# Graph attention layer: normalised node projection, edge softmax, aggregation and residual

A Trainium2 kernel in raw Bass, and a series of changes to it. Each change is traced through the code, then its result is given.

The node stage takes 14 groups of seven 128-row blocks: the vector engine centres and scales each row, the tensor engine transposes and projects it, and the projected rows are stored to `table`. The edge stage takes groups of 16 tiles of 128 edges; sync loads edge attributes, gpsimd gathers source rows by index, and rings of three slots hold `eattr`, `gath` and `onehot`. In it the tensor engine transposes and multiplies into PSUM, the scalar engine copies out and takes exponentials, and the vector engine forms attention scores, segment maxima and weighted rows. One-hot matmuls in six batches sum each group's rows, and the vector engine adds the sums into `acc_b` one tile at a time. Most hand-overs between engines are semaphore counts of the group number, and a last stage divides by the softmax sums and adds the input.

## The inputs

The reference program's inputs, by name, type and shape:

~~~text
x: float32 [12500, 128]
src: int32 [200000]
dst: int32 [200000]
edge_attr_64: float32 [200000, 64]
L0_gnn_W_node: float32 [128, 128]
L0_gnn_W_edge: float32 [128, 64]
L0_gnn_a: float32 [4, 96]
~~~

## The kernel

This version passes the check below. Parts that the changes do not touch are left out, as marked.

~~~python
import concourse.bass as bass
from concourse import mybir
from contextlib import ExitStack
N_NODES, N_EDGES, NODE_DIM, EDGE_DIM = 12500, 200000, 128, 64
HEADS, HD = 4, 32
P = 128
N_BLOCKS = -(-N_NODES // P)
N_TILES = -(-N_EDGES // P)
TB = -(-(N_TILES + N_BLOCKS - 1) // P)
NS = TB * P
GS = 16
NG = NS // GS
RING = 3
HS = HEADS * GS
ROW = NODE_DIM + HEADS
HC = HD + 1
ACC = HEADS * HC
PAD_DST = 1 << 20
NODE_GROUP = 7
N_NODE_GROUPS = N_BLOCKS // NODE_GROUP
EPS = 1e-5
def gat_kernel(nc, x, src, dst, ea, w_node, w_edge, a, out):
    f32, bf16, i32 = mybir.dt.float32, mybir.dt.bfloat16, mybir.dt.int32
    ALU = mybir.AluOpType
    ACT = mybir.ActivationFunctionType
    X = mybir.AxisListType.X
    ds = bass.ds
    table = nc.dram_tensor("node_table", [N_BLOCKS * P, ROW], f32, kind="Internal").ap()
    ctx = ExitStack()
    with ctx:
        def sb(name, shape, dt):
            return ctx.enter_context(nc.sbuf_tensor(name, shape, dt))
        def pb(name, shape, dt=f32):
            return ctx.enter_context(nc.psum_tensor(name, shape, dt))
        def sem(name):
            return ctx.enter_context(nc.semaphore(name))
# ... lines 37 to 99 left out
        def v3(t, cols):
            return t.rearrange("p (a c) -> p a c", c=cols)
# ... lines 102 to 118 left out
        with ExitStack() as stage:
            def ssem(name):
                return stage.enter_context(nc.semaphore(name))
            def ssb(name, shape, dt):
                return stage.enter_context(nc.sbuf_tensor(name, shape, dt))
# ... lines 124 to 138 left out
            with nc.Block() as block:
                @block.sync
                def _(sp):
                    sp.dma_start(v3(i_dst, P), tiles(1)).then_inc(s_ints, 16)
                    sp.dma_start(v3(i_src, P), src.rearrange("(k q p) -> q k p", q=P, p=P)).then_inc(s_ints, 16)
                    sp.dma_start(v3(i_other, P), tiles(0)).then_inc(s_prev, 16)
                    sp.dma_start(wn[:, :], w_node).then_inc(s_w, 16)
                    for j in range(2):
                        sp.dma_start(we2[:, j, :], w_edge).then_inc(s_w, 16)
                    sp.wait_ge(s_amat0, 1)
                    for h in range(HEADS):
                        sp.dma_start(a_mat[h * HD:(h + 1) * HD, h:3 * HEADS:HEADS],
                                     a[h, :].rearrange("(s d) -> d s", s=3),
                                     allow_slow_non_contiguous=True).then_inc(s_a, 16)
                    sp.wait_ge(s_prev_free, 1)
                    sp.dma_start(v3(i_other, P), tiles(2)).then_inc(s_next, 16)
                @block.gpsimd
                def _(pool):
                    pool.memset(ident[:, :], 0.0).then_inc(s_id0, 1)
                    pool.wait_ge(s_id0, 1)
                    pool.affine_select(out=ident[:, :], in_=ident[:, :], compare_op=ALU.not_equal, fill=1.0,
                                       base=0, pattern=[[-1, P]], channel_multiplier=1).then_inc(s_id, 1)
                    for n, (view, pattern, base_, mult) in enumerate((
                            (i_iota, [[1, 2 * P]], 0, 0), (i_iota[:, 0:1], [[1, 1]], 0, 1),
                            (i_iota[:, 0:TB], [[P, TB]], 0, 1), (i_iota[:, 0:TB], [[P, TB]], 0, 0))):
                        if n:
                            pool.wait_ge(s_iota_free, n)
                        pool.iota(view, pattern=pattern, base=base_, channel_multiplier=mult).then_inc(s_iota, 1)
                    pool.wait_ge(s_iota_free, 4)
                    pool.iota(block_s[:, :].bitcast(i32), pattern=[[1, NS]], base=0, channel_multiplier=0).then_inc(s_iota, 1)
                    pool.wait_ge(s_iota_free, 5)
                    pool.iota(v3(block_s[:, :].bitcast(i32), P), pattern=[[P * P, TB], [1, P]], base=0,
                              channel_multiplier=P).then_inc(s_iota, 1)
                @block.vector
                def _(dve):
# ... lines 174 to 178 left out
                    V = nc.vector
# ... lines 180 to 271 left out
                def _(pe):
                    T = nc.tensor
# ... lines 274 to 293 left out
                    def bc(t):
                        return t.broadcast_to((P, P))
# ... lines 296 to 310 left out
        with ExitStack() as stage:
            def ssem(name):
                return stage.enter_context(nc.semaphore(name))
            def ssb(name, shape, dt):
                return stage.enter_context(nc.sbuf_tensor(name, shape, dt))
            W = NODE_GROUP
            WP = NODE_DIM + 2 * HEADS
            WD = W * NODE_DIM
            xg = gath_flat[:, 0:2 * WD].rearrange("p (q w d) -> p q w d", q=2, w=W)
            xc, sq, hn = (gath_flat[:, n * WD:(n + 1) * WD].rearrange("p (w d) -> p w d", w=W) for n in (2, 3, 4))
            hn_t = gath_flat[:, 5 * WD:6 * WD]
            rows = oh_flat[:, 0:2 * W * ROW].rearrange("p (q w r) -> p q w r", q=2, w=W)
            tres = oh_flat[:, 2 * W * ROW:2 * W * ROW + 2 * N_BLOCKS * HEADS].rearrange("p (a b) -> p a b", a=2)
            st = ssb("st", [P, 6, W], f32)
            names = ("sum mean centered squared varsum var std rstd hn hn_t_ps hn_t h_ps rows6 rows1 tgt").split()
            s = {n: ssem("node_" + n) for n in names}
# ... lines 327 to 329 left out
            tab_g = table.rearrange("(g i p) d -> g p i d", i=W, p=P)
            def bcw(t):
                return t.unsqueeze(2).broadcast_to((P, W, NODE_DIM))
            def h_bank(n):
                return bank[2 + n // 3][:, (n % 3) * WP:(n % 3 + 1) * WP]
            with nc.Block() as block:
                @block.sync
                def _(sp):
                    def load(g, q):
                        sp.dma_start(xg[:, q, :, :], x_g[g, :, :, :] if isinstance(g, int) else x_g[ds(g, 1), :, :, :].rearrange("g p i d -> (g p) i d")).then_inc(s_x[q], 16)
                    def store(g, q):
                        sp.dma_start(tab_g[g, :, :, :] if isinstance(g, int) else tab_g[ds(g, 1), :, :, :].rearrange("g p i d -> (g p) i d"), rows[:, q, :, :]).then_inc(s_rows[q], 16)
                    load(0, 0)
                    load(1, 1)
                    for g in range(N_NODE_GROUPS):
                        if g + 2 < N_NODE_GROUPS:
                            sp.wait_ge(s["centered"], g + 1)
                            load(g + 2, g % 2)
                        sp.wait_ge(s["rows1"], g + 1)
                        store(g, g % 2)
                    for q in range(2):
                        sp.wait_ge(s_rows[q], 16 * (N_NODE_GROUPS // 2))
                @block.vector
                def _(dve):
                    V = nc.vector
                    V.memset(acc[:, :], 0.0).then_inc(s_acc0, 1)
                    def evacuate(g, q):
                        dve.wait_ge(s["h_ps"], g + 1)
                        if g >= 2:
                            dve.wait_ge(s_rows[q], 16 * (g // 2))
                        for b in range(2):
                            last = V.tensor_copy(rows[:, q, 3 * b:3 * b + 3, :], v3(bank[2 + b][:, 0:3 * WP], WP)[:, :, 0:ROW])
                        last.then_inc(s["rows6"], 1)
                        V.tensor_copy(rows[:, q, 6, :], h_bank(6)[:, 0:ROW]).then_inc(s["rows1"], 1)
                        for b in range(2):
                            V.tensor_copy(tgt[:, g * W + 3 * b:g * W + 3 * b + 3, :], v3(bank[2 + b][:, 0:3 * WP], WP)[:, :, ROW:WP])
                        V.tensor_copy(tgt[:, g * W + 6, :], h_bank(6)[:, ROW:WP]).then_inc(s["tgt"], 1)
                    for g in range(N_NODE_GROUPS):
                        q = g % 2
                        dve.wait_ge(s_x[q], 16 * (g // 2 + 1))
                        V.reduce_sum(st[:, 0, :], xg[:, q, :, :], X).then_inc(s["sum"], 1)
                        dve.wait_ge(s["sum"], g + 1)
                        V.tensor_scalar(st[:, 1, :], st[:, 0, :], 1.0 / NODE_DIM, None, ALU.mult).then_inc(s["mean"], 1)
                        dve.wait_ge(s["mean"], g + 1)
                        V.tensor_tensor(xc[:, :, :], xg[:, q, :, :], bcw(st[:, 1, :]), ALU.subtract).then_inc(s["centered"], 1)
                        dve.wait_ge(s["squared"], g + 1)
                        V.reduce_sum(st[:, 2, :], sq[:, :, :], X).then_inc(s["varsum"], 1)
                        dve.wait_ge(s["varsum"], g + 1)
                        V.tensor_scalar(st[:, 3, :], st[:, 2, :], 1.0 / NODE_DIM, EPS, ALU.mult, ALU.add).then_inc(s["var"], 1)
                        dve.wait_ge(s["std"], g + 1)
                        V.reciprocal(st[:, 5, :], st[:, 4, :]).then_inc(s["rstd"], 1)
                        dve.wait_ge(s["rstd"], g + 1)
                        if g:
                            dve.wait_ge(s["hn_t_ps"], g)
                        V.tensor_tensor(hn[:, :, :], xc[:, :, :], bcw(st[:, 5, :]), ALU.mult).then_inc(s["hn"], 1)
                        if g:
                            evacuate(g - 1, 1 - q)
                    evacuate(N_NODE_GROUPS - 1, (N_NODE_GROUPS - 1) % 2)
                    dve.wait_ge(s["tgt"], N_NODE_GROUPS)
                    n = 0
                    full = tgt[:, :, :].rearrange("p b h -> p (b h)")
                    for i in range(3):
                        part = tgt_parts[:, i, :, :].rearrange("p b h -> p (b h)")
                        V.tensor_copy(part, full).then_inc(s_split, 1)
                        n += 1
                        dve.wait_ge(s_split, n)
                        if i < 2:
                            V.tensor_tensor(tres[:, i, :], full, part, ALU.subtract).then_inc(s_split, 1)
                            n += 1
                            dve.wait_ge(s_split, n)
                            full = tres[:, i, :]
                    dve.wait_ge(s_ttps, 1)
                    V.tensor_copy(tgt_t[0:N_BLOCKS, :, :], ps_oht[0:N_BLOCKS, 0:3 * HEADS, :]).then_inc(s_split, 1)
                @block.scalar
                def _(act):
                    S = nc.scalar
                    for g in range(N_NODE_GROUPS):
                        act.wait_ge(s["centered"], g + 1)
                        if g:
                            act.wait_ge(s["varsum"], g)
                        S.activation(sq[:, :, :], xc[:, :, :], ACT.Square).then_inc(s["squared"], 1)
                        act.wait_ge(s["var"], g + 1)
                        S.activation(st[:, 4, :], st[:, 3, :], ACT.Sqrt).then_inc(s["std"], 1)
                        act.wait_ge(s["hn_t_ps"], g + 1)
                        if g:
                            act.wait_ge(s["h_ps"], g)
                        S.activation(hn_t[:, 0:4 * P], bank[0][:, :], ACT.Relu)
                        S.activation(hn_t[:, 4 * P:], bank[1][:, 0:3 * P], ACT.Relu).then_inc(s["hn_t"], 1)
                @block.tensor
                def _(pe):
                    T = nc.tensor
                    for g in range(N_NODE_GROUPS):
                        pe.wait_ge(s["hn"], g + 1)
                        if g:
                            pe.wait_ge(s["hn_t"], g)
                        for n in range(W):
                            last = T.transpose(bank[n // 4][:, (n % 4) * P:(n % 4 + 1) * P], hn[:, n, :], ident[:, :])
                        last.then_inc(s["hn_t_ps"], 1)
                        pe.wait_ge(s["hn_t"], g + 1)
                        if g:
                            pe.wait_ge(s["tgt"], g)
                        for n in range(W):
                            last = T.matmul(h_bank(n), hn_t[:, n * P:(n + 1) * P], w_proj[:, :], start=True, stop=True)
                        last.then_inc(s["h_ps"], 1)
                    pe.wait_ge(s_split, 5)
                    for c in range(3 * HEADS):
                        last = T.transpose(ps_oht[0:N_BLOCKS, c, :], tgt_parts[:, c // HEADS, :, c % HEADS], ident_b[:, :])
                    last.then_inc(s_ttps, 1)
        E_BANK = bank[0:2]
        EDGE_BANK, ROW_BANK = bank[2], bank[3]
        SUM_BANK = bank[4:6]
# ... lines 441 to 449 left out
        with ExitStack() as stage:
            def ssem(name):
                return stage.enter_context(nc.semaphore(name))
# ... lines 453 to 459 left out
            def bsh(t):
                return t.unsqueeze(1).broadcast_to((t.shape[0], HEADS, GS))
            def flat(t):
                return t.rearrange("p h s -> p (h s)")
# ... lines 464 to 469 left out
            BATCHES = [list(range(t, min(t + 3, GS))) for t in range(0, GS, 3)]
            ENDS = [b[-1] for b in BATCHES]
            FRONT = RING + 2
            assert (NG - FRONT) % RING == 0
            with nc.Block() as block:
                @block.sync
                def _(sp):
                    def body(g, wait=True):
                        for part in range(GS // 8):
                            _, starts = nc.values_load_multi_w_load_instructions(
                                start_row[0:1, ds(g.n * GS + 8 * part, 8)], engines=[mybir.EngineType.SP], min_val=0,
                                max_val=(N_TILES - 1) * P, skip_runtime_bounds_check_because="tile numbers times 128")
                            if part == 0 and wait:
                                sp.wait_ge(s["eattr_ps"], g.n - (RING - 1))
                            for j in range(8):
                                sp.dma_start(eattr[:, g.slot, 8 * part + j, :], ea[ds(starts[j], P), :]).then_inc(s_ea[g.slot], 16)
                    for k in range(FRONT):
                        body(Group(k), wait=k >= RING)
                    with sp.Fori(0, (NG - FRONT) // RING) as i:
                        for k in range(RING):
                            body(Group(FRONT + k, i))
                @block.gpsimd
                def _(pool):
                    def body(g, wait=True):
                        pool.wait_ge(s["idx"], g.n + 1)
                        if wait:
                            pool.wait_ge(s["vals"], g.n - (RING - 1))
                        pool.sem_inc(s["pool_go"], 1)
                        for j in range(GS):
                            nc.gpsimd.indirect_dma_start(
                                out=gath[:, g.slot, j, :], out_offset=None, in_=table,
                                in_offset=bass.IndirectOffsetOnAxis(ap=idx[:, g.slot, j:j + 1], axis=0)).then_inc(s_g[g.slot], 16)
                    for k in range(FRONT):
                        body(Group(k), wait=k >= RING)
                    with pool.Fori(0, (NG - FRONT) // RING) as i:
                        for k in range(RING):
                            body(Group(FRONT + k, i))
                def iterations(eng, start, body, finish):
                    start(Group(0), Group(1))
                    body(Group(0), None, Group(1), Group(2))
                    body(Group(1), Group(0), Group(2), Group(3))
                    with eng.Fori(0, (NG - FRONT) // RING) as i:
                        for k in range(2, 2 + RING):
                            body(Group(k, i), Group(k - 1, i), Group(k + 1, i), Group(k + 2, i))
                    for k in range(NG - RING, NG):
                        body(Group(k), Group(k - 1), *(Group(k + n) if k + n < NG else None for n in (1, 2)))
                    finish(Group(NG - 1))
                @block.tensor
                def _(pe):
                    T = nc.tensor
                    def edge_transposes(g):
                        pe.wait_ge(s_ea[g.slot], (g.uses + 1) * (16 * GS))
                        for t in range(2):
                            if not g.first:
                                pe.wait_ge(s["z" if t == 0 else "rel_r"], g.n)
                            for j in range(4):
                                last = T.transpose(E_BANK[t][:, j * P:(j + 1) * P],
                                                   eattr[:, g.slot, 8 * t + 2 * j:8 * t + 2 * j + 2, :].rearrange("p a d -> p (a d)"), ident[:, :])
                        last.then_inc(s["eattr_ps"], 1)
                    def slot_targets(g):
                        pe.wait_ge(s["eattr_t0"], g.n + 1)
                        for c in range(3 * HEADS):
                            last = T.matmul(ps_tgt_slot[:, c * GS:(c + 1) * GS], tgt_t[0:N_BLOCKS, c, :],
                                            block_1h[0:N_BLOCKS, ds(g.n * GS, GS)], start=True, stop=True)
                        last.then_inc(s["tgt_slot_ps"], 1)
                    def edge_parts(g, t):
                        if t == 0 and not g.first:
                            pe.wait_ge(s["u"], g.n)
                        pe.wait_ge(s[f"eattr_t{t}"], g.n + 1)
                        for j in range(4):
                            c = 4 * t + j
                            last = T.matmul(ps_se_flat[:, 8 * c:8 * c + 8], eattr_t[:, t, j * P:(j + 1) * P], w_eatt[:, :],
                                            start=True, stop=True)
                        if t == 1:
                            last.then_inc(s["se_ps"], 1)
                    def onehot_transposes(g):
                        pe.wait_ge(s["onehot_b"], g.n + 1)
                        if not g.first:
# ... lines 548 to 550 left out
                        last.then_inc(s["oht_ps"], 1)
                    def target_parts(g):
                        pe.wait_ge(s["oht"], g.n + 1)
                        pe.wait_ge(s["tgt_slot"], g.n + 1)
                        for j in range(GS):
                            for part in range(3):
                                last = T.matmul(ps_te[:, HEADS * j:HEADS * (j + 1)], onehot_t[:, j, :],
                                                tgt_slot[:, HEADS * part:HEADS * (part + 1), j], start=(part == 0), stop=(part == 2))
                        last.then_inc(s["te_ps"], 1)
                    def to_rows(g):
                        pe.wait_ge(s["att"], g.n + 1)
                        pe.sem_inc(s["pe_go"], 1)
                        T.transpose(ps_att_r, flat(att[:, g.slot, :, :]), ident[:, :])
                        T.transpose(ps_rel_r, flat(relg[:, :, :]), ident[:, :]).then_inc(s["rowsT_ps"], 1)
                    def ends(g):
                        pe.wait_ge(s["rmax"], g.n + 1)
                        if not g.first:
                            pe.wait_ge(s["enm"], g.n)
                        pe.sem_inc(s["pe_go"], 1)
                        T.transpose(ps_lrow, rmax[:, P - 1:P], ident[0:HS, 0:HS])
                        T.transpose(ps_frow, rmax[:, 0:1], ident[0:HS, 0:HS]).then_inc(s["ends_ps"], 1)
                    def to_columns(g):
                        pe.wait_ge(s["drop"], g.n + 1)
                        T.matmul(ps_cols[:, 0:1], flat(cfirst[0:1, :, :]), ones[0:1, 0:1], start=True, stop=True)
                        T.matmul(ps_cols[:, 1:2], flat(clast[0:1, :, :]), ones[0:1, 0:1], start=True, stop=True)
                        T.matmul(ps_drop, ones[0:1, :], drop[0:1, :], start=True, stop=True).then_inc(s["cols_ps"], 1)
                    def maxima(g):
                        pe.wait_ge(s["mx"], g.n + 1)
                        pe.wait_ge(s["alpha_arg"], g.n + 1)
                        pe.sem_inc(s["pe_go"], 1)
                        T.transpose(ps_m, mx[:, :], ident[0:HS, 0:HS]).then_inc(s["m_ps"], 1)
                    def sums(g, batch):
                        if g is None:
                            return
                        if batch == 0:
                            pe.wait_ge(s["vals"], g.n + 1)
                        if batch >= 2:
                            pe.wait_ge(s["added"], g.n * GS + (ENDS[batch - 2] + 1))
                        elif not g.first:
                            pe.wait_ge(s["added"], g.n * GS + (ENDS[batch - 2] + 1 - GS))
                        for j in BATCHES[batch]:
                            last = T.matmul(SUM_BANK[batch % 2][:, (j % 3) * ACC:(j % 3 + 1) * ACC], onehot[:, g.slot, j, :],
                                            vals[:, j, :], start=True, stop=True)
                        last.then_inc(s["sum_ps"], 1)
                    def body(g, prev, nxt, second):
                        def ahead(step, *more):
                            if nxt:
                                step(nxt, *more)
                        sums(prev, 0)
                        sums(prev, 1)
                        ends(g)
                        ahead(edge_parts, 0)
                        sums(prev, 2)
                        ahead(edge_parts, 1)
                        to_columns(g)
                        ahead(onehot_transposes)
                        sums(prev, 3)
                        maxima(g)
                        sums(prev, 4)
                        ahead(target_parts)
                        sums(prev, 5)
                        ahead(to_rows)
                        if second:
                            edge_transposes(second)
                            slot_targets(second)
                    def start(g, second):
                        edge_transposes(g)
                        slot_targets(g)
                        onehot_transposes(g)
                        edge_parts(g, 0)
                        edge_parts(g, 1)
                        target_parts(g)
                        to_rows(g)
                        edge_transposes(second)
                        slot_targets(second)
                    iterations(pe, start, body, lambda g: [sums(g, b) for b in range(len(BATCHES))])
                @block.scalar
                def _(act):
                    S = nc.scalar
                    for k in range(RING):
                        S.copy(idx[:, k, :], src_s[:, k * GS:(k + 1) * GS]).then_inc(s["idx"], 1)
                    def edges_out(g):
                        act.wait_ge(s["eattr_ps"], g.n + 1)
                        if not g.first:
                            act.wait_ge(s["se_ps"], g.n)
                        for t in range(2):
                            S.copy(eattr_t[:, t, :], E_BANK[t][:, :]).then_inc(s[f"eattr_t{t}"], 1)
                        act.wait_ge(s["tgt_slot_ps"], g.n + 1)
                        if not g.first:
                            act.wait_ge(s["te_ps"], g.n)
                        S.copy(flat(tgt_slot[:, :, :]), ps_tgt_slot).then_inc(s["tgt_slot"], 1)
                    def onehot_cast(g):
                        act.wait_ge(s["onehot"], g.n + 1)
                        if not g.first:
                            act.wait_ge(s["oht_ps"], g.n)
                        S.copy(onehot_b[:, :, :], onehot[:, g.slot, :, :]).then_inc(s["onehot_b"], 1)
                    def onehot_out(g):
                        act.wait_ge(s["oht_ps"], g.n + 1)
                        S.copy(onehot_t[:, :, :], ps_oht[:, :, :]).then_inc(s["oht"], 1)
                    def rows_out(g):
                        act.wait_ge(s["rowsT_ps"], g.n + 1)
                        S.activation(att_r[:, g.slot, :], ps_att_r, ACT.Relu).then_inc(s["att_r"], 1)
                        S.copy(rel_r[:, g.slot, :], ps_rel_r).then_inc(s["rel_r"], 1)
                    def exponentials(g):
                        act.wait_ge(s["arg"], g.n + 1)
                        S.activation(ex[:, :, :], arg[:, :, :], ACT.Exp).then_inc(s["ex"], 1)
                        S.activation(flat(enm[:, :, :]), ps_m, ACT.Exp, scale=-1.0).then_inc(s["enm"], 1)
                        if not g.first:
                            act.wait_ge(s["scaled"], g.n)
                        S.activation(alpha[:, :], alpha_arg[:, :], ACT.Exp).then_inc(s["alpha"], 1)
                    def next_idx(g):
                        act.wait_ge(s_g[g.slot], (g.uses + 1) * (16 * GS))
                        S.copy(idx[:, g.slot, :], src_s[:, ds((g.n + RING) * GS, GS)]).then_inc(s["idx"], 1)
                    def body(g, prev, nxt, second):
                        if nxt:
                            onehot_cast(nxt)
                            onehot_out(nxt)
                        exponentials(g)
                        if nxt:
                            rows_out(nxt)
                        if second:
                            edges_out(second)
                        if not (isinstance(g.n, int) and g.n + RING >= NG):
                            next_idx(g)
                    def start(g, second):
                        for step in (edges_out, onehot_cast, onehot_out, rows_out):
                            step(g)
                        edges_out(second)
                    iterations(act, start, body, lambda g: None)
                @block.vector
                def _(dve):
                    V = nc.vector
                    n1 = HEADS * (GS + 1)
                    thru_v = thru[0:1, 0:n1].rearrange("p (h s) -> p h s", h=HEADS)
                    def slots(g):
                        return ds(g.n * GS, GS)
                    def load_blocks(g):
                        blocks = []
                        for part in range(GS // 8):
                            _, b = nc.values_load_multi_w_load_instructions(
                                block_row[0:1, ds(g.n * GS + 8 * part, 8)], engines=[mybir.EngineType.DVE], min_val=0,
                                max_val=N_BLOCKS, skip_runtime_bounds_check_because="clamped to N_BLOCKS in stage 1")
                            blocks += b
                        return blocks
                    def block_acc(b):
                        return acc_b[:, ds(b, 1), :].rearrange("p b c -> p (b c)")
                    def rescale(g, blocks):
# ... lines 698 to 700 left out
                        a_h = block_acc(blocks[0]).rearrange("p (h c) -> p h c", h=HEADS)
                        V.tensor_tensor(a_h, a_h, alpha[:, :].unsqueeze(2).broadcast_to((P, HEADS, HC)), ALU.mult).then_inc(s["scaled"], 1)
                    def add(g, blocks, j):
                        if j == 0:
                            dve.wait_ge(s["scaled"], g.n + 1)
                        else:
                            dve.wait_ge(s["added"], g.n * GS + j)
                        if j % 3 == 0:
                            dve.wait_ge(s["sum_ps"], g.n * len(BATCHES) + (j // 3 + 1))
                        a_blk = block_acc(blocks[j])
                        V.tensor_tensor(a_blk, a_blk, SUM_BANK[(j // 3) % 2][:, (j % 3) * ACC:(j % 3 + 1) * ACC], ALU.add).then_inc(s["added"], 1)
                    def group_keys(g):
                        if not g.first:
                            dve.wait_ge(s["rowsT_ps"], g.n)
                        V.tensor_copy(relg[:, :, :], bsh(rel_s[:, slots(g)])).then_inc(s["relg"], 1)
                    def make_onehot(g):
                        dve.wait_ge(s["relg"], g.n + 1)
                        V.tensor_tensor(onehot[:, g.slot, :, :], iota[:, 0:P].unsqueeze(1).broadcast_to((P, GS, P)),
                                        relg[:, 0, :].unsqueeze(2).broadcast_to((P, GS, P)), ALU.is_equal).then_inc(s["onehot"], 1)
                    def add_source(g):
                        dve.wait_ge(s["se_ps"], g.n + 1)
                        dve.wait_ge(s_g[g.slot], (g.uses + 1) * (16 * GS))
                        V.tensor_tensor(u[:, :, :], gath[:, g.slot, :, NODE_DIM:ROW].rearrange("p s h -> p h s"), ps_se, ALU.add).then_inc(s["u"], 1)
                    def add_target(g):
                        dve.wait_ge(s["u"], g.n + 1)
                        dve.wait_ge(s["te_ps"], g.n + 1)
                        V.tensor_tensor(z[:, :, :], u[:, :, :], ps_te.rearrange("p (s h) -> p h s", h=HEADS), ALU.add).then_inc(s["z"], 1)
                    def leaky(g):
                        dve.wait_ge(s["z"], g.n + 1)
                        V.scalar_tensor_tensor(out=flat(att[:, g.slot, :, :]), in0=flat(z[:, :, :]), scalar=0.2,
                                               in1=flat(z[:, :, :]), op0=ALU.mult, op1=ALU.max).then_inc(s["att"], 1)
                    def same_key(g):
                        dve.wait_ge(s["rel_r"], g.n + 1)
                        r = rel_r[:, g.slot, :]
                        V.tensor_tensor(same[:, 1:P], r[:, 1:P], r[:, 0:P - 1], ALU.is_equal).then_inc(s["same"], 1)
                    def run_max_forward(g):
                        dve.wait_ge(s["same"], g.n + 1)
                        V.tensor_tensor_scan(fmax[:, :], same[:, 0:P], att_r[:, g.slot, :], 0.0, ALU.mult, ALU.max).then_inc(s["fwd"], 1)
                    def run_max(g):
                        dve.wait_ge(s["fwd"], g.n + 1)
                        V.tensor_tensor_scan(rmax[:, ::-1], same[:, P:0:-1], fmax[:, ::-1], 0.0, ALU.mult, ALU.max).then_inc(s["rmax"], 1)
                    def thru_flags(g):
                        V.tensor_copy(thru_v[:, :, 1:GS + 1], bsh(thru_row[0:1, slots(g)])).then_inc(s["thru"], 1)
                    def end_values(g):
                        dve.wait_ge(s["ends_ps"], g.n + 1)
# ... lines 746 to 748 left out
                        V.tensor_tensor(fcont[:, :, 0:GS], ps_frow.rearrange("p (h s) -> p h s", h=HEADS), bsh(eq_row[0:1, slots(g)]),
                                        ALU.mult).then_inc(s["fcont"], 1)
                    def ends_forward(g):
                        dve.wait_ge(s["lmax"], g.n + 1)
# ... lines 753 to 767 left out
                    def carry_over(g):
                        dve.wait_ge(s["drop"], g.n + 1)
                        V.tensor_copy(lmax[:, :, 0:1], mrun[:, :, GS:GS + 1]).then_inc(s["carry"], 1)
                    def spread_ends(g):
                        dve.wait_ge(s["cols_ps"], g.n + 1)
                        r = rel_r[:, g.slot, :]
                        V.tensor_scalar(from_first[:, :], r, r[:, 0:1], ps_cols[:, 0:1], ALU.is_equal, ALU.mult).then_inc(s["from_first"], 1)
                        V.tensor_scalar(from_last[:, :], r, r[:, P - 1:P], ps_cols[:, 1:2], ALU.is_equal, ALU.mult).then_inc(s["from_last"], 1)
                    def alpha_argument(g):
                        if not g.first:
                            dve.wait_ge(s["alpha"], g.n)
                        V.tensor_scalar(alpha_arg[:, :], ps_drop, first_ind[:, ds(g.n, 1)], None, ALU.mult).then_inc(s["alpha_arg"], 1)
                    def max_first(g):
                        dve.wait_ge(s["from_first"], g.n + 1)
                        V.tensor_tensor(rm1[:, :], rmax[:, :], from_first[:, :], ALU.max).then_inc(s["rm1"], 1)
                    def max_last(g):
                        dve.wait_ge(s["rm1"], g.n + 1)
                        dve.wait_ge(s["from_last"], g.n + 1)
                        V.tensor_tensor(mx[:, :], rm1[:, :], from_last[:, :], ALU.max).then_inc(s["mx"], 1)
                    def exponent(g):
                        dve.wait_ge(s["m_ps"], g.n + 1)
                        V.tensor_tensor(flat(arg[:, :, :]), flat(att[:, g.slot, :, :]), ps_m, ALU.subtract).then_inc(s["arg"], 1)
                    vh = vals[:, :, :].rearrange("p s (h c) -> p s h c", h=HEADS)
                    def weighted_rows(g):
                        dve.wait_ge(s["ex"], g.n + 1)
                        if not g.first:
                            dve.wait_ge(s["sum_ps"], g.n * len(BATCHES))
                        V.tensor_tensor(vh[:, :, :, 0:HD], gath[:, g.slot, :, 0:NODE_DIM].rearrange("p s (h c) -> p s h c", h=HEADS),
                                        ex[:, :, :].rearrange("p h s -> p s h").unsqueeze(3).broadcast_to((P, GS, HEADS, HD)), ALU.mult).then_inc(s["vals_h"], 1)
                    def last_edges(g):
                        dve.wait_ge(s["enm"], g.n + 1)
                        V.tensor_tensor(lastex[:, :, :], enm[:, :, :], bsh(last_s[:, slots(g)]), ALU.mult).then_inc(s["lastex"], 1)
                    def weights(g):
                        dve.wait_ge(s["lastex"], g.n + 1)
                        dve.wait_ge(s["vals_h"], g.n + 1)
                        V.tensor_tensor(vh[:, :, :, HD], ex[:, :, :].rearrange("p h s -> p s h"), lastex[:, :, :].rearrange("p h s -> p s h"),
                                        ALU.add).then_inc(s["vals"], 1)
                    def body(g, prev, nxt, second):
                        if nxt:
                            group_keys(nxt)
                        same_key(g)
                        run_max_forward(g)
                        if nxt:
                            make_onehot(nxt)
                        run_max(g)
                        blocks = load_blocks(prev) if prev else None
                        left = list(range(GS)) if prev else []
                        def adds(n):
                            for _ in range(n):
                                if left:
                                    add(prev, blocks, left.pop(0))
                        if prev:
                            rescale(prev, blocks)
                        thru_flags(g)
                        adds(1)
                        end_values(g)
                        adds(1)
                        ends_forward(g)
                        adds(1)
                        ends_base(g)
                        adds(1)
                        ends_backward(g)
                        adds(1)
                        ends_out(g)
                        adds(2)
                        spread_ends(g)
                        alpha_argument(g)
                        max_first(g)
                        carry_over(g)
                        max_last(g)
                        adds(2)
                        exponent(g)
                        adds(3)
                        if nxt:
                            add_source(nxt)
                            adds(1)
                            add_target(nxt)
                            adds(1)
                            leaky(nxt)
                        adds(GS)
                        last_edges(g)
                        weighted_rows(g)
                        weights(g)
                    def start(g, second):
                        for step in (group_keys, make_onehot, add_source, add_target, leaky):
                            step(g)
                    def finish(g):
                        blocks = load_blocks(g)
                        rescale(g, blocks)
                        for j in range(GS):
                            add(g, blocks, j)
                    iterations(dve, start, body, finish)
        with ExitStack() as stage:
            def ssem(name):
                return stage.enter_context(nc.semaphore(name))
            def ssb(name, shape, dt):
                return stage.enter_context(nc.sbuf_tensor(name, shape, dt))
            W = 2 * NODE_GROUP
# ... lines 866 to 872 left out
            with nc.Block() as block:
                @block.sync
                def _(sp):
                    for g in range(n_out):
                        if g >= 2:
                            sp.wait_ge(s_y, g - 1)
                        sp.dma_start(xo[:, g % 2, :, :], x_g[g, :, :, :]).then_inc(s_x[g % 2], 16)
                @block.scalar
                def _(act):
                    for g in range(n_out):
                        act.wait_ge(s_y, g + 1)
                        act.dma_start(out_g[g, :, :, :], yo[:, g % 2, :, :]).then_inc(s_out[g % 2], 16)
                    for q in range(2):
                        act.wait_ge(s_out[q], 16 * len(range(q, n_out, 2)))
                @block.vector
                def _(dve):
                    V = nc.vector
                    for g in range(n_out):
                        q = g % 2
                        a4 = acc_b[:, g * W:(g + 1) * W, :].rearrange("p b (h c) -> p (b h) c", h=HEADS)
                        V.tensor_scalar(den[:, 0, :], a4[:, :, HD], 0.0, None, ALU.is_equal).then_inc(s_e, 1)
                        dve.wait_ge(s_e, g + 1)
                        V.tensor_tensor(den[:, 1, :], a4[:, :, HD], den[:, 0, :], ALU.add).then_inc(s_d, 1)
                        dve.wait_ge(s_d, g + 1)
                        V.reciprocal(den[:, 0, :], den[:, 1, :]).then_inc(s_r, 1)
                        dve.wait_ge(s_r, g + 1)
                        if g >= 2:
                            dve.wait_ge(s_out[q], 16 * (g // 2))
                        y3 = yo[:, q, :, :].rearrange("p b (h c) -> p (b h) c", h=HEADS)
                        V.tensor_tensor(y3, a4[:, :, 0:HD], den[:, 0, :].unsqueeze(2).broadcast_to((P, W * HEADS, HD)), ALU.mult).then_inc(s_m, 1)
                        dve.wait_ge(s_m, g + 1)
                        dve.wait_ge(s_x[q], 16 * (g // 2 + 1))
                        V.tensor_tensor(yo[:, q, :, :], yo[:, q, :, :], xo[:, q, :, :], ALU.add).then_inc(s_y, 1)
def kernel(**inputs):
# ... lines 907 to 922 left out
    args = [nc.dram_tensor(n, v.shape, mybir.dt.from_np(v.dtype), kind="ExternalInput").ap() for n, v in arrays.items()]
    out = nc.dram_tensor("out_dram", (N_BLOCKS * P, NODE_DIM), mybir.dt.float32, kind="ExternalOutput").ap()
# ... lines 925 to 928 left out
~~~

## The check

Each version is built for the chip and then run in the instruction-level simulator with its race detector on. The run must end, and the outputs must be finite and agree with the reference within bounds. A version can fail by a data race (a PSUM bank conflict among them), a semaphore race, a deadlock, NaN or inf, wrong values, a read of memory that it has not written, or a refusal by the build. The simulator fills memory that was never written with NaN and refuses most reads of bytes that still belong to an earlier tile.

## Change 1, to the kernel above

~~~diff
--- before.py
+++ after.py
@@ -559,6 +559,7 @@
                         last.then_inc(s["te_ps"], 1)
                     def to_rows(g):
                         pe.wait_ge(s["att"], g.n + 1)
+                        pe.wait_ge(s["relg"], g.n + 1)
                         pe.sem_inc(s["pe_go"], 1)
                         T.transpose(ps_att_r, flat(att[:, g.slot, :, :]), ident[:, :])
                         T.transpose(ps_rel_r, flat(relg[:, :, :]), ident[:, :]).then_inc(s["rowsT_ps"], 1)
@@ -597,15 +598,13 @@
                             if nxt:
                                 step(nxt, *more)
                         sums(prev, 0)
+                        ends(g)
                         sums(prev, 1)
-                        ends(g)
-                        ahead(edge_parts, 0)
                         sums(prev, 2)
-                        ahead(edge_parts, 1)
                         to_columns(g)
                         ahead(onehot_transposes)
+                        maxima(g)
                         sums(prev, 3)
-                        maxima(g)
                         sums(prev, 4)
                         ahead(target_parts)
                         sums(prev, 5)
@@ -613,6 +612,8 @@
                         if second:
                             edge_transposes(second)
                             slot_targets(second)
+                            edge_parts(second, 0)
+                            edge_parts(second, 1)
                     def start(g, second):
                         edge_transposes(g)
                         slot_targets(g)
@@ -623,6 +624,8 @@
                         to_rows(g)
                         edge_transposes(second)
                         slot_targets(second)
+                        edge_parts(second, 0)
+                        edge_parts(second, 1)
                     iterations(pe, start, body, lambda g: [sums(g, b) for b in range(len(BATCHES))])
                 @block.scalar
                 def _(act):
@@ -647,6 +650,10 @@
                     def onehot_out(g):
                         act.wait_ge(s["oht_ps"], g.n + 1)
                         S.copy(onehot_t[:, :, :], ps_oht[:, :, :]).then_inc(s["oht"], 1)
+                    def group_keys(g):
+                        if not g.first:
+                            act.wait_ge(s["rowsT_ps"], g.n)
+                        S.copy(relg[:, :, :], bsh(rel_s[:, ds(g.n * GS, GS)])).then_inc(s["relg"], 1)
                     def rows_out(g):
                         act.wait_ge(s["rowsT_ps"], g.n + 1)
                         S.activation(att_r[:, g.slot, :], ps_att_r, ACT.Relu).then_inc(s["att_r"], 1)
@@ -663,8 +670,8 @@
                         S.copy(idx[:, g.slot, :], src_s[:, ds((g.n + RING) * GS, GS)]).then_inc(s["idx"], 1)
                     def body(g, prev, nxt, second):
                         if nxt:
-                            onehot_cast(nxt)
                             onehot_out(nxt)
+                            group_keys(nxt)
                         exponentials(g)
                         if nxt:
                             rows_out(nxt)
@@ -672,10 +679,13 @@
                             edges_out(second)
                         if not (isinstance(g.n, int) and g.n + RING >= NG):
                             next_idx(g)
+                        if second:
+                            onehot_cast(second)
                     def start(g, second):
-                        for step in (edges_out, onehot_cast, onehot_out, rows_out):
+                        for step in (edges_out, onehot_cast, onehot_out, group_keys, rows_out):
                             step(g)
                         edges_out(second)
+                        onehot_cast(second)
                     iterations(act, start, body, lambda g: None)
                 @block.vector
                 def _(dve):
@@ -709,14 +719,9 @@
                             dve.wait_ge(s["sum_ps"], g.n * len(BATCHES) + (j // 3 + 1))
                         a_blk = block_acc(blocks[j])
                         V.tensor_tensor(a_blk, a_blk, SUM_BANK[(j // 3) % 2][:, (j % 3) * ACC:(j % 3 + 1) * ACC], ALU.add).then_inc(s["added"], 1)
-                    def group_keys(g):
-                        if not g.first:
-                            dve.wait_ge(s["rowsT_ps"], g.n)
-                        V.tensor_copy(relg[:, :, :], bsh(rel_s[:, slots(g)])).then_inc(s["relg"], 1)
                     def make_onehot(g):
-                        dve.wait_ge(s["relg"], g.n + 1)
                         V.tensor_tensor(onehot[:, g.slot, :, :], iota[:, 0:P].unsqueeze(1).broadcast_to((P, GS, P)),
-                                        relg[:, 0, :].unsqueeze(2).broadcast_to((P, GS, P)), ALU.is_equal).then_inc(s["onehot"], 1)
+                                        rel_s[:, slots(g)].unsqueeze(2).broadcast_to((P, GS, P)), ALU.is_equal).then_inc(s["onehot"], 1)
                     def add_source(g):
                         dve.wait_ge(s["se_ps"], g.n + 1)
                         dve.wait_ge(s_g[g.slot], (g.uses + 1) * (16 * GS))
@@ -803,12 +808,8 @@
                         V.tensor_tensor(vh[:, :, :, HD], ex[:, :, :].rearrange("p h s -> p s h"), lastex[:, :, :].rearrange("p h s -> p s h"),
                                         ALU.add).then_inc(s["vals"], 1)
                     def body(g, prev, nxt, second):
-                        if nxt:
-                            group_keys(nxt)
                         same_key(g)
                         run_max_forward(g)
-                        if nxt:
-                            make_onehot(nxt)
                         run_max(g)
                         blocks = load_blocks(prev) if prev else None
                         left = list(range(GS)) if prev else []
@@ -845,12 +846,15 @@
                             adds(1)
                             leaky(nxt)
                         adds(GS)
+                        if second:
+                            make_onehot(second)
                         last_edges(g)
                         weighted_rows(g)
                         weights(g)
                     def start(g, second):
-                        for step in (group_keys, make_onehot, add_source, add_target, leaky):
+                        for step in (make_onehot, add_source, add_target, leaky):
                             step(g)
+                        make_onehot(second)
                     def finish(g):
                         blocks = load_blocks(g)
                         rescale(g, blocks)
~~~

The change moves `group_keys` to the scalar engine, builds `onehot` from `rel_s` and casts it one group earlier, runs `edge_parts` one group earlier, and reorders the tensor engine's steps. Two things are to be checked: whether `make_onehot(second)` writes its `onehot` slot only after `sums(prev)` has finished reading it, and whether `edge_parts(second)` overwrites `ps_se` only after `add_source(nxt)` has read it.

`make_onehot(second)` writes the `onehot` slot of group g+2. With `RING = 3` that is the slot of g-1, which `sums(prev, batch)` reads on the tensor engine. The 16 tiles form 6 batches, each raising `s["sum_ps"]` on its last matmul. In the vector body the write stands behind `adds(GS)`, which empties `left`, and the adds of that list wait up to `sum_ps` at 6·prev.n + 6. By the Trainium skill's TensorE page matmuls complete in program order, so that count ends all sixteen reads before the write is issued. At g = 0 there is no `prev`, and groups 0, 1 and 2 take three fresh slots.

`ps_se` is read by `add_source(nxt)`, which raises `s["u"]`. `edge_parts(second, 0)` first passes `pe.wait_ge(s["u"], g.n)` with g.n = nxt.n + 1, the count `add_source(nxt)` completes; the call for t = 1 follows on the same queue. No circle forms, because `add_source(nxt)` needs the gather of its own slot and `se_ps` from `edge_parts(nxt, 1)`, issued one body earlier or in `start`. `relg`, now written by the scalar engine, is read behind `to_rows`'s own wait on `s["relg"]`.

Verdict: it passes the check.

Result: the version passed the check.

## Change 2, on top of change 1

~~~diff
--- before.py
+++ after.py
@@ -317,7 +317,8 @@
             WP = NODE_DIM + 2 * HEADS
             WD = W * NODE_DIM
             xg = gath_flat[:, 0:2 * WD].rearrange("p (q w d) -> p q w d", q=2, w=W)
-            xc, sq, hn = (gath_flat[:, n * WD:(n + 1) * WD].rearrange("p (w d) -> p w d", w=W) for n in (2, 3, 4))
+            sq, hn = (gath_flat[:, n * WD:(n + 1) * WD].rearrange("p (w d) -> p w d", w=W) for n in (3, 4))
+            xc = [gath_flat[:, n * WD:(n + 1) * WD].rearrange("p (w d) -> p w d", w=W) for n in (2, 6)]
             hn_t = gath_flat[:, 5 * WD:6 * WD]
             rows = oh_flat[:, 0:2 * W * ROW].rearrange("p (q w r) -> p q w r", q=2, w=W)
             tres = oh_flat[:, 2 * W * ROW:2 * W * ROW + 2 * N_BLOCKS * HEADS].rearrange("p (a b) -> p a b", a=2)
@@ -333,6 +334,9 @@
             def h_bank(n):
                 return bank[2 + n // 3][:, (n % 3) * WP:(n % 3 + 1) * WP]
             with nc.Block() as block:
+                @block.gpsimd
+                def _(pool):
+                    pool.memset(acc[:, :], 0.0).then_inc(s_acc0, 1)
                 @block.sync
                 def _(sp):
                     def load(g, q):
@@ -352,7 +356,6 @@
                 @block.vector
                 def _(dve):
                     V = nc.vector
-                    V.memset(acc[:, :], 0.0).then_inc(s_acc0, 1)
                     def evacuate(g, q):
                         dve.wait_ge(s["h_ps"], g + 1)
                         if g >= 2:
@@ -364,24 +367,31 @@
                         for b in range(2):
                             V.tensor_copy(tgt[:, g * W + 3 * b:g * W + 3 * b + 3, :], v3(bank[2 + b][:, 0:3 * WP], WP)[:, :, ROW:WP])
                         V.tensor_copy(tgt[:, g * W + 6, :], h_bank(6)[:, ROW:WP]).then_inc(s["tgt"], 1)
-                    for g in range(N_NODE_GROUPS):
+                    def center(g):
                         q = g % 2
                         dve.wait_ge(s_x[q], 16 * (g // 2 + 1))
                         V.reduce_sum(st[:, 0, :], xg[:, q, :, :], X).then_inc(s["sum"], 1)
                         dve.wait_ge(s["sum"], g + 1)
                         V.tensor_scalar(st[:, 1, :], st[:, 0, :], 1.0 / NODE_DIM, None, ALU.mult).then_inc(s["mean"], 1)
                         dve.wait_ge(s["mean"], g + 1)
-                        V.tensor_tensor(xc[:, :, :], xg[:, q, :, :], bcw(st[:, 1, :]), ALU.subtract).then_inc(s["centered"], 1)
+                        if g >= 2:
+                            dve.wait_ge(s["hn"], g - 1)
+                        V.tensor_tensor(xc[q], xg[:, q, :, :], bcw(st[:, 1, :]), ALU.subtract).then_inc(s["centered"], 1)
+                    center(0)
+                    for g in range(N_NODE_GROUPS):
+                        q = g % 2
                         dve.wait_ge(s["squared"], g + 1)
                         V.reduce_sum(st[:, 2, :], sq[:, :, :], X).then_inc(s["varsum"], 1)
                         dve.wait_ge(s["varsum"], g + 1)
                         V.tensor_scalar(st[:, 3, :], st[:, 2, :], 1.0 / NODE_DIM, EPS, ALU.mult, ALU.add).then_inc(s["var"], 1)
+                        if g + 1 < N_NODE_GROUPS:
+                            center(g + 1)
                         dve.wait_ge(s["std"], g + 1)
                         V.reciprocal(st[:, 5, :], st[:, 4, :]).then_inc(s["rstd"], 1)
                         dve.wait_ge(s["rstd"], g + 1)
                         if g:
                             dve.wait_ge(s["hn_t_ps"], g)
-                        V.tensor_tensor(hn[:, :, :], xc[:, :, :], bcw(st[:, 5, :]), ALU.mult).then_inc(s["hn"], 1)
+                        V.tensor_tensor(hn[:, :, :], xc[q], bcw(st[:, 5, :]), ALU.mult).then_inc(s["hn"], 1)
                         if g:
                             evacuate(g - 1, 1 - q)
                     evacuate(N_NODE_GROUPS - 1, (N_NODE_GROUPS - 1) % 2)
@@ -403,13 +413,17 @@
                 @block.scalar
                 def _(act):
                     S = nc.scalar
-                    for g in range(N_NODE_GROUPS):
+                    def square(g):
                         act.wait_ge(s["centered"], g + 1)
                         if g:
                             act.wait_ge(s["varsum"], g)
-                        S.activation(sq[:, :, :], xc[:, :, :], ACT.Square).then_inc(s["squared"], 1)
+                        S.activation(sq[:, :, :], xc[g % 2], ACT.Square).then_inc(s["squared"], 1)
+                    square(0)
+                    for g in range(N_NODE_GROUPS):
                         act.wait_ge(s["var"], g + 1)
                         S.activation(st[:, 4, :], st[:, 3, :], ACT.Sqrt).then_inc(s["std"], 1)
+                        if g + 1 < N_NODE_GROUPS:
+                            square(g + 1)
                         act.wait_ge(s["hn_t_ps"], g + 1)
                         if g:
                             act.wait_ge(s["h_ps"], g)
~~~

The change gives `xc` two buffers in `gath_flat`, runs `center` and `square` one group ahead in the node stage, and moves the zeroing of `acc` to gpsimd. Two things are to be checked: whether each `xc` buffer lies in free columns and is rewritten only after its `square` and `hn` reads, and whether the gpsimd memset of `acc` completes before any later access to `acc`.

`WD` is 7 · 128 = 896 columns. `xg` takes 0 to 1792, `xc[0]` 1792 to 2688, then `sq`, `hn` and `hn_t` run to 5376, and `xc[1]` takes 5376 to 6272. `gath` holds 3 · 16 · 132 = 6336 columns, so the seventh piece fits and overlaps nothing. `center(g)` rewrites the buffer of group g-2 behind `dve.wait_ge(s["hn"], g - 1)`, which counts the `hn` product of g-2. That product followed `std`, `var`, `varsum` and the wait on `squared` for g-2, so both reads are over. `square(g + 1)` waits for `centered` at g+2, and `center(g + 1)` is issued before the vector engine waits for `std`, so neither holds the other.

The memset is the only line of the node block that names `acc`; `rescale` and `add` reach it through `acc_b` in the next `nc.Block()`. The boundary between blocks orders finished work: the vector engine's last write here, `tgt_t`, is read there by the first `slot_targets` behind `s_ea`, a DMA count, and `s["eattr_t0"]`, a scalar-engine count, and behind no vector-engine count. The same boundary puts the gpsimd memset ahead of the first update.

Verdict: it passes the check.

Result: the version passed the check.

## Change 3, to the kernel above

~~~diff
--- before.py
+++ after.py
@@ -505,14 +505,14 @@
                         for k in range(RING):
                             body(Group(FRONT + k, i))
                 def iterations(eng, start, body, finish):
-                    start(Group(0), Group(1))
-                    body(Group(0), None, Group(1), Group(2))
-                    body(Group(1), Group(0), Group(2), Group(3))
+                    start(Group(0))
+                    body(Group(0), None, Group(1))
+                    body(Group(1), Group(0), Group(2))
                     with eng.Fori(0, (NG - FRONT) // RING) as i:
                         for k in range(2, 2 + RING):
-                            body(Group(k, i), Group(k - 1, i), Group(k + 1, i), Group(k + 2, i))
+                            body(Group(k, i), Group(k - 1, i), Group(k + 1, i))
                     for k in range(NG - RING, NG):
-                        body(Group(k), Group(k - 1), *(Group(k + n) if k + n < NG else None for n in (1, 2)))
+                        body(Group(k), Group(k - 1), Group(k + 1) if k + 1 < NG else None)
                     finish(Group(NG - 1))
                 @block.tensor
                 def _(pe):
@@ -592,28 +592,27 @@
                             last = T.matmul(SUM_BANK[batch % 2][:, (j % 3) * ACC:(j % 3 + 1) * ACC], onehot[:, g.slot, j, :],
                                             vals[:, j, :], start=True, stop=True)
                         last.then_inc(s["sum_ps"], 1)
-                    def body(g, prev, nxt, second):
+                    def body(g, prev, nxt):
                         def ahead(step, *more):
                             if nxt:
                                 step(nxt, *more)
+                        ahead(edge_transposes)
+                        ahead(slot_targets)
                         sums(prev, 0)
+                        ends(g)
                         sums(prev, 1)
-                        ends(g)
+                        ahead(onehot_transposes)
                         ahead(edge_parts, 0)
+                        to_columns(g)
                         sums(prev, 2)
+                        maxima(g)
                         ahead(edge_parts, 1)
-                        to_columns(g)
-                        ahead(onehot_transposes)
+                        ahead(target_parts)
                         sums(prev, 3)
-                        maxima(g)
                         sums(prev, 4)
-                        ahead(target_parts)
                         sums(prev, 5)
                         ahead(to_rows)
-                        if second:
-                            edge_transposes(second)
-                            slot_targets(second)
-                    def start(g, second):
+                    def start(g):
                         edge_transposes(g)
                         slot_targets(g)
                         onehot_transposes(g)
@@ -621,8 +620,6 @@
                         edge_parts(g, 1)
                         target_parts(g)
                         to_rows(g)
-                        edge_transposes(second)
-                        slot_targets(second)
                     iterations(pe, start, body, lambda g: [sums(g, b) for b in range(len(BATCHES))])
                 @block.scalar
                 def _(act):
@@ -661,21 +658,19 @@
                     def next_idx(g):
                         act.wait_ge(s_g[g.slot], (g.uses + 1) * (16 * GS))
                         S.copy(idx[:, g.slot, :], src_s[:, ds((g.n + RING) * GS, GS)]).then_inc(s["idx"], 1)
-                    def body(g, prev, nxt, second):
+                    def body(g, prev, nxt):
                         if nxt:
+                            edges_out(nxt)
                             onehot_cast(nxt)
                             onehot_out(nxt)
                         exponentials(g)
                         if nxt:
                             rows_out(nxt)
-                        if second:
-                            edges_out(second)
                         if not (isinstance(g.n, int) and g.n + RING >= NG):
                             next_idx(g)
-                    def start(g, second):
+                    def start(g):
                         for step in (edges_out, onehot_cast, onehot_out, rows_out):
                             step(g)
-                        edges_out(second)
                     iterations(act, start, body, lambda g: None)
                 @block.vector
                 def _(dve):
@@ -802,14 +797,13 @@
                         dve.wait_ge(s["vals_h"], g.n + 1)
                         V.tensor_tensor(vh[:, :, :, HD], ex[:, :, :].rearrange("p h s -> p s h"), lastex[:, :, :].rearrange("p h s -> p s h"),
                                         ALU.add).then_inc(s["vals"], 1)
-                    def body(g, prev, nxt, second):
+                    def body(g, prev, nxt):
                         if nxt:
                             group_keys(nxt)
                         same_key(g)
                         run_max_forward(g)
                         if nxt:
                             make_onehot(nxt)
-                        run_max(g)
                         blocks = load_blocks(prev) if prev else None
                         left = list(range(GS)) if prev else []
                         def adds(n):
@@ -835,20 +829,20 @@
                         max_first(g)
                         carry_over(g)
                         max_last(g)
+                        adds(1)
+                        exponent(g)
                         adds(2)
-                        exponent(g)
-                        adds(3)
+                        weighted_rows(g)
+                        last_edges(g)
                         if nxt:
                             add_source(nxt)
-                            adds(1)
+                        weights(g)
+                        if nxt:
                             add_target(nxt)
                             adds(1)
                             leaky(nxt)
                         adds(GS)
-                        last_edges(g)
-                        weighted_rows(g)
-                        weights(g)
-                    def start(g, second):
+                    def start(g):
                         for step in (group_keys, make_onehot, add_source, add_target, leaky):
                             step(g)
                     def finish(g):
~~~

The change drops the `second` group from `iterations`, runs edge transposes and slot targets for `nxt` in each body, takes `run_max(g)` out of the vector body, and moves `weighted_rows` and `weights` ahead of the last adds. Two things are to be checked: whether `rmax` is written and signalled for every group `ends` awaits, and whether the adds preceding `weighted_rows` let `sum_ps` reach its awaited count.

`run_max(g)` writes `rmax` and carries `.then_inc(s["rmax"], 1)`, one increment per body against the g.n + 1 that `ends(g)` waits for. The definition stays, but the vector body goes from `make_onehot(nxt)` straight to `load_blocks`. In the first body the tensor engine finishes `edge_transposes` and `slot_targets` of group 1 and stops in `ends(0)` at `rmax` ≥ 1. The vector engine stops in `end_values(0)` at `ends_ps` ≥ 1, which `ends(0)` would raise. The scalar engine stops in `onehot_out` of group 1 at `oht_ps` ≥ 2, whose transposes are queued behind `ends(0)`. Gpsimd needs `idx` at 4 and has 3, since `next_idx` is behind the scalar engine's wait. No engine can move.

The adds hold a second fault. Before `weighted_rows(g)` come 5 + 2 + 1 + 2 = 10 adds, and it waits for all six batches of `prev` in `sum_ps`. Batch 5 waits for `added` at `ENDS[3] + 1` = 12, so that too would stall. It needs a `prev`, hence group 1, while `rmax` stops group 0.

Verdict: it deadlocks.

Result: the version deadlocked.

~~~text
DeadlockException: Deadlock detected!
simulate(): machine quiescent with 15 timeline(s) still parked — deadlock:
  The program has branches, so an instruction said to be still to come may never run.
  Core 0: PE is stuck at I-3033 (EventSemaphore, just before kernel.py:570): rmax (Sem171) is 0 and must be >= 1. Nothing found on this core adds to it.
  Core 0: PL is stuck
~~~
